# A change to a kernel

A Trainium2 kernel in raw Bass. Each change is traced through the code before it is run; then its result is given, and at the end why.

## The inputs

From the reference program:

~~~python
kernel_name = 'mk_seq_preln_d4_jaxref_r8_bd7ac8'
~~~

The reference program's inputs, by name, type and shape:

~~~text
L0_attn_hidden_states: float32 [8, 512, 128]
L0_attn_q_proj_w: float32 [128, 128]
L0_attn_k_proj_w: float32 [128, 128]
L0_attn_v_proj_w: float32 [128, 128]
L0_attn_b_proj_w: float32 [4, 128]
L0_attn_q_conv_w: float32 [128, 4]
L0_attn_k_conv_w: float32 [128, 4]
L0_attn_v_conv_w: float32 [128, 4]
L0_attn_fir_short_w: float32 [4, 32, 5]
L0_attn_fir_long_w: float32 [4, 32, 64]
L0_attn_fuse_w1: float32 [128, 144]
L0_attn_fuse_b1: float32 [128]
L0_attn_fuse_w2: float32 [4, 128]
L0_attn_fuse_b2: float32 [4]
L0_attn_logit_temp: float32 [1]
L0_attn_res_scale_short: float32 [1]
L0_attn_res_scale_long: float32 [1]
L0_attn_o_norm_w: float32 [32]
L0_attn_o_proj_w: float32 [128, 128]
L0_ffn_Wr: float32 [128, 8]
L0_ffn_br: float32 [8]
L0_ffn_W1: float32 [8, 128, 512]
L0_ffn_W2: float32 [8, 512, 128]
L1_attn_Wq: float32 [4, 128, 128]
L1_attn_Wk: float32 [4, 128, 128]
L1_attn_Wv: float32 [4, 128, 128]
L1_attn_Wo: float32 [4, 128, 128]
L1_attn_bo: float32 [4, 128]
L1_attn_ln1_g: float32 [4, 128]
L1_attn_ln1_b: float32 [4, 128]
L1_attn_W1: float32 [4, 128, 512]
L1_attn_b1: float32 [4, 512]
L1_attn_W2: float32 [4, 512, 128]
L1_attn_b2: float32 [4, 128]
L1_attn_ln2_g: float32 [4, 128]
L1_attn_ln2_b: float32 [4, 128]
L1_ffn_gate_w: float32 [8, 128]
L1_ffn_ln_gamma: float32 [128]
L1_ffn_ln_beta: float32 [128]
L1_ffn_fc1s: float32 [8, 512, 128]
L1_ffn_b1s: float32 [8, 512]
L1_ffn_fc2s: float32 [8, 128, 512]
L1_ffn_b2s: float32 [8, 128]
L2_attn_ln1_g: float32 [128]
L2_attn_ln1_b: float32 [128]
L2_attn_ln2_g: float32 [128]
L2_attn_ln2_b: float32 [128]
L2_attn_rms_in_w: float32 [128]
L2_attn_Wq: float32 [128, 128]
L2_attn_Wk: float32 [128, 128]
L2_attn_Wv: float32 [128, 256]
L2_attn_conv_q_w: float32 [128, 4]
L2_attn_conv_k_w: float32 [128, 4]
L2_attn_conv_v_w: float32 [256, 4]
L2_attn_Wa: float32 [128, 4]
L2_attn_dt_bias: float32 [4]
L2_attn_A_log: float32 [4]
L2_attn_Wb: float32 [128, 4]
L2_attn_Wg: float32 [128, 256]
L2_attn_o_norm_w: float32 [64]
L2_attn_Wo: float32 [256, 128]
L2_attn_W2: float32 [128, 128]
L2_attn_b2: float32 [128]
L2_ffn_wqkv: float32 [2, 128, 1536]
L2_ffn_q_scale: float32 [2, 64]
L2_ffn_k_scale: float32 [2, 64]
L2_ffn_wo: float32 [2, 512, 128]
L2_ffn_ln_g: float32 [2, 128]
L2_ffn_ln_b: float32 [2, 128]
L2_ffn_w1: float32 [2, 128, 682]
L2_ffn_b1: float32 [2, 682]
L2_ffn_w2: float32 [2, 341, 128]
L2_ffn_b2: float32 [2, 128]
L3_attn_W_write: float32 [128, 128]
L3_attn_W_read: float32 [128, 128]
L3_attn_decay: float32 []
L3_attn_log_alpha: float32 []
L3_ffn_Wgate: float32 [128, 8]
L3_ffn_bgate: float32 [8]
L3_ffn_W1: float32 [8, 128, 256]
L3_ffn_b1: float32 [8, 256]
L3_ffn_W2: float32 [8, 128, 256]
L3_ffn_b2: float32 [8, 256]
L3_ffn_Wg: float32 [8, 256, 256]
L3_ffn_bg: float32 [8, 256]
L3_ffn_Wl: float32 [8, 256, 256]
L3_ffn_bl: float32 [8, 256]
L3_ffn_W3: float32 [8, 256, 128]
L3_ffn_b3: float32 [8, 128]
~~~

## The kernel

This version passes the check below. Parts that the changes do not touch are left out, as marked.

~~~python
from contextlib import ExitStack
import numpy as np
import concourse.bass as bass
from concourse import mybir
F32, BF16 = mybir.dt.float32, mybir.dt.bfloat16
ALU = mybir.AluOpType
ACT = mybir.ActivationFunctionType
AX = mybir.AxisListType.X
P = 128
BATCH, SEQ, DIM = 8, 512, 128
TILES = SEQ // P
BANK = 512
LANES = 2
LANE_BANKS = 4
# ... lines 15 to 19 left out
class View:
    def __init__(self, steps, unit, strict):
        self.steps, self.unit, self.strict = steps, unit, strict
    def step(self, name=None):
        s = self.steps
        s.count += 1
        if name is not None:
            s.marks[self.unit, name] = s.count
        return s.sem, 1
    def mark(self, name):
        self.steps.marks[self.unit, name] = self.steps.count
    def at(self, name):
        if self.strict:
            return self.steps.sem, self.steps.marks[self.unit, name]
        return self.steps.sem, 1
    def last(self):
        return self.steps.sem, max(self.steps.count, 1)
class Note:
    def then_inc(self, sem, value):
        return self
# ... lines 40 to 45 left out
    def wait_ge(self, sem, value):
        if self.passed.get(sem.name, 0) < value:
            self.passed[sem.name] = value
            if self.real is not None:
                self.real.wait_ge(sem, value)
# ... lines 51 to 75 left out
        self.copy = real.copy if on else noted
# ... lines 77 to 91 left out
class Unit:
    def __init__(self, run, stage, b, before=None):
        self.b, self.lane, self.stage, self.before, self.after, self.previous = b, b % LANES, stage, before, None, None
# ... lines 95 to 97 left out
        self.rows, self.psum = slice(b * TILES, (b + 1) * TILES), run.psum[self.lane]
        self.pe, self.act, self.dve, self.pool = (View(run.steps[e, self.lane], (stage, b), run.strict)
                                                  for e in ("PE", "ACT", "DVE", "POOL"))
class Run:
    def __init__(self, nc, sems, marks, banks):
        on = nc is not None
        self.strict, self.banks, self.c = on, banks, None
# ... lines 105 to 122 left out
        for engine in (self.pe, self.act, self.dve, self.pool):
            self.meet(engine)
    def weights_landed(self, name):
        for engine in (self.pe, self.act, self.dve, self.pool):
# ... lines 127 to 165 left out
        tensor, at = piece[0], piece[1]
# ... lines 167 to 173 left out
    where, cols, at = {}, [], 0
# ... lines 175 to 183 left out
    def __init__(self, tensor, where, at=0):
        self.tensor, self.where, self.at = tensor, where, at
    def __call__(self, name, rows=None, cols=None):
        at, r, c = self.where[name]
# ... lines 188 to 239 left out
        self.tensor, self.where, at = tensor, {}, 0
# ... lines 241 to 277 left out
def turn(pe, u, c, bank, blocks, name, rows=P):
# ... lines 279 to 295 left out
    step = 1
# ... lines 297 to 339 left out
        for at in range(0, ROOM // P, BLANK_ROWS):
# ... lines 341 to 346 left out
        at = BATCH * TILES * picks
        self.chunk_row, self.chunk_expert = (run.indices[:, at + n * self.n:at + (n + 1) * self.n] for n in range(2))
        self.earlier, self.ones = (arena.take(P // 2).bitcast(BF16) for _ in range(2))
# ... lines 350 to 352 left out
        self.more, self.before = arena.take(EXPERTS, MOST_CHUNKS), arena.take(EXPERTS, EXPERTS)
# ... lines 354 to 466 left out
    rows, part, at = spread.rearrange("(t p) d -> p t d", p=P), Y.shape[1] // ROW_BUFFERS, []
# ... lines 468 to 472 left out
HEADS, DK = 4, 32
SMALL, QUARTERS = 32, 4
SMALL_LEVELS = 5
INVERTED = 2 * HEADS
# ... lines 477 to 481 left out
def every_head(mask):
    return mask.unsqueeze(1).broadcast_to([P, HEADS, P])
def every_chunk(mask):
    return mask.unsqueeze(1).broadcast_to([P, 2, P])
def pair_of(bank):
    return bank[:, :].rearrange("p (c a n) -> p c a n", c=2, a=2)
# ... lines 488 to 495 left out
def quarter(i):
    return slice(i * SMALL, (i + 1) * SMALL)
def half_of(g):
    return slice(2 * g * SMALL, 2 * (g + 1) * SMALL)
def delta_phases(pair):
    names = [f"score{pair}"]
# ... lines 502 to 507 left out
class Delta:
    def __init__(self, c, arena, dv, scaled):
        self.c, self.dv, self.width = c, dv, HEADS * dv
        self.NT, self.AT, self.X, self.XT, self.T1 = (arena.take(2, HEADS, P) for _ in range(5))
# ... lines 512 to 515 left out
        self.strict = arena.take(INVERTED, 2 * SMALL)
        self.strict_half = [self.strict[:, :, n * SMALL:(n + 1) * SMALL] for n in range(2)]
        self.part = blocks(whole(self.T1)[:, 0:small], SMALL)
        self.x_half, self.part_half = (blocks(whole(v)[:, 2 * small:], 2 * SMALL) for v in (self.X, self.T1))
        self.NT8, self.XT8 = (v.rearrange("p c h n -> p (c h) n") for v in (self.NT, self.XT))
        self.U = [arena.take(HEADS, dv) for _ in range(2)]
        self.S, self.gain = arena.take(HEADS * dv), arena.take(HEADS * dv)
        self.own = c(f"blocks{dv}")
        self.qS = arena.take(HEADS, dv) if scaled else None
    def score_pe(self, pe, u, pair, kT, kbq):
        for hh in range(HEADS):
# ... lines 527 to 531 left out
            made.then_inc(*u.pe.step(f"score{pair}_{hh}"))
        yield f"score{pair}"
    def start_dve(self, dve, u):
        dve.memset(self.XT, 0.0).then_inc(*u.dve.step())
        dve.memset(self.strict, 0.0).then_inc(*u.dve.step("strict_cleared"))
    def levels_pe(self, pe, u, pair, between):
        b = u.banks
        for n in range(1, SMALL_LEVELS):
            pe.wait_ge(*u.dve.at(f"x{pair}_{n - 1}"))
            if n == 1:
                pe.wait_ge(*u.act.at(f"strict{pair}"))
            for m in range(INVERTED):
                for g in map(half_of, range(2)):
                    made = pe.matmul(b[2][g, m * SMALL:(m + 1) * SMALL], self.strict[g, m, :], self.x[g, m, :])
# ... lines 546 to 550 left out
            for m in range(INVERTED):
                for q in map(quarter, range(QUARTERS)):
                    made = pe.matmul(packed(b[3][q, m * half:(m + 1) * half], n), self.part[q, m, :],
                                     odd_blocks(self.xt[q, m, :], n))
            made.then_inc(*u.pe.step(f"right{pair}_{n}"))
            next(between, None)
            yield f"right{pair}_{n}"
        pe.wait_ge(*u.dve.at(f"x{pair}_{SMALL_LEVELS - 1}"))
        for m in range(INVERTED):
            for i in (0, 2):
                made = pe.matmul(b[2][quarter(i + 1), m * SMALL:(m + 1) * SMALL], self.NT8[quarter(i), m, quarter(i + 1)],
                                 self.x[quarter(i), m, :])
        made.then_inc(*u.pe.step(f"left{pair}_5"))
        next(between, None)
        yield f"left{pair}_5"
        pe.wait_ge(*u.act.at(f"part{pair}_5"))
        pe.wait_ge(*u.dve.at(f"part{pair}_5"))
        for m in range(INVERTED):
            for i in (0, 2):
                made = pe.matmul(b[3][quarter(i), m * SMALL:(m + 1) * SMALL], self.part[quarter(i + 1), m, :],
                                 self.xt[quarter(i + 1), m, :])
        made.then_inc(*u.pe.step(f"right{pair}_5"))
        next(between, None)
        yield f"right{pair}_5"
        half = 2 * SMALL
        pe.wait_ge(*u.act.at(f"joined{pair}"))
        for m in range(INVERTED):
            made = pe.transpose(b[0][0:half, m * half:(m + 1) * half], self.XT8[0:half, m, 0:half],
                                self.c("ident", rows=(0, half), cols=(0, half)))
        made.then_inc(*u.pe.step(f"turned{pair}"))
        next(between, None)
        yield f"turn{pair}"
        pe.wait_ge(*u.act.at(f"x_half{pair}"))
        for m in range(INVERTED):
            made = pe.matmul(b[2][half:P, m * half:(m + 1) * half], self.NT8[0:half, m, half:P], self.x_half[0:half, m, :])
        made.then_inc(*u.pe.step(f"left{pair}_6"))
        next(between, None)
        yield f"left{pair}_6"
        pe.wait_ge(*u.act.at(f"part_half{pair}"))
        pe.wait_ge(*u.dve.at(f"joined{pair}"))
        for m in range(INVERTED):
            made = pe.matmul(b[3][0:half, m * half:(m + 1) * half], self.part_half[half:P, m, :], self.XT8[half:P, m, half:P])
# ... lines 593 to 601 stand in the diff
            yield f"left{pair}_{n}"
            yield f"right{pair}_{n}"
        act.wait_ge(*u.dve.at(f"xt{pair}_{SMALL_LEVELS - 1}"))
        for i in (0, 1):
            act.copy(self.XT8[quarter(i), :, quarter(i)], self.xt[quarter(i)]).then_inc(*u.act.step())
        act.wait_ge(*u.pe.at(f"left{pair}_5"))
        act.copy(self.part[quarter(1)], of_heads(b[2], INVERTED * SMALL, SMALL)[quarter(1)]).then_inc(*u.act.step(f"part{pair}_5"))
        for i in (2, 3):
            act.copy(self.XT8[quarter(i), :, quarter(i)], self.xt[quarter(i)]).then_inc(*u.act.step())
        yield f"left{pair}_5"
        act.wait_ge(*u.pe.at(f"right{pair}_5"))
        act.mul(self.XT8[quarter(0), :, quarter(1)], of_heads(b[3], INVERTED * SMALL, SMALL)[quarter(0)], -1.0).then_inc(
            *u.act.step(f"joined{pair}"))
        yield f"right{pair}_5"
        act.wait_ge(*u.pe.at(f"turned{pair}"))
        act.copy(self.x_half[0:half], of_heads(b[0], BANK, half)[0:half]).then_inc(*u.act.step(f"x_half{pair}"))
        yield f"turn{pair}"
        act.wait_ge(*u.pe.at(f"left{pair}_6"))
        act.copy(self.part_half[half:P], of_heads(b[2], BANK, half)[half:P]).then_inc(*u.act.step(f"part_half{pair}"))
        yield f"left{pair}_6"
        yield f"right{pair}_6"
    def level0_dve(self, dve, u, pair):
        dve.wait_ge(*u.act.at(f"strict{pair}"))
        dve.tensor_tensor(self.part, *self.strict_half, ALU.add).then_inc(*u.dve.step())
        dve.wait_ge(*u.dve.last())
        dve.tensor_tensor(self.part, self.part, per_tile(self.c("small0"), INVERTED), ALU.mult).then_inc(*u.dve.step())
        dve.wait_ge(*u.dve.last())
        dve.tensor_tensor(self.xt, per_tile(self.c("small_ident"), INVERTED), self.part, ALU.subtract).then_inc(*u.dve.step())
        dve.wait_ge(*u.dve.last())
        dve.transpose(self.x_columns, self.xt_columns).then_inc(*u.dve.step(f"x{pair}_0"))
    def levels_dve(self, dve, u, pair, between):
        b, half = u.banks, 2 * SMALL
        for n in range(1, SMALL_LEVELS):
            next(between, None)
            dve.wait_ge(*u.pe.at(f"left{pair}_{n}"))
            dve.tensor_tensor(self.part, of_heads(b[2], INVERTED * SMALL, SMALL), per_tile(self.c(f"small{n}"), INVERTED),
                              ALU.mult).then_inc(*u.dve.step(f"part{pair}_{n}"))
            yield f"left{pair}_{n}"
            next(between, None)
            dve.wait_ge(*u.pe.at(f"right{pair}_{n}"))
# ... lines 642 to 650 left out
        dve.tensor_copy(self.part[quarter(3)], of_heads(b[2], INVERTED * SMALL, SMALL)[quarter(3)]).then_inc(
# ... lines 652 to 655 left out
        dve.tensor_scalar(self.XT8[quarter(2), :, quarter(3)], of_heads(b[3], INVERTED * SMALL, SMALL)[quarter(2)], -1.0, None,
# ... lines 657 to 670 left out
    def values_pe(self, pe, u, chunk, vb):
# ... lines 672 to 674 left out
        for hh in range(HEADS):
# ... lines 676 to 686 left out
L0_ATTN_GROUPS = TILES * HEADS
def layout_l0_attn(w):
    bc = lambda v: np.broadcast_to(np.reshape(v, (1, -1)), (P, np.size(v)))
    stat_w = np.zeros((HEADS, 32, P), np.float32)
    stat_w[:, :L0_ATTN_STATS, :] = w["fuse_w1"][:, DIM:].T[None]
    return [("q", w["q_proj_w"].T), ("k", w["k_proj_w"].T), ("v", w["v_proj_w"].T), ("beta", w["b_proj_w"].T),
# ... lines 693 to 697 left out
            ("o_norm", np.tile(w["o_norm_w"], HEADS)[:, None]), ("o", w["o_proj_w"].T),
# ... lines 699 to 707 left out
class L0AttnLane:
    def __init__(self, c, arena, vT, shortT, vearly, vrow):
# ... lines 710 to 712 left out
        self.before = {name: arena.take(L0_ATTN_CONV - 1 + SEQ) for name in "qkv"}
        self.stat_rows = arena.take(TILES, HEADS, 32)
        self.z, self.zT = arena.take(TILES, P), arena.take(SEQ)
        self.qrow, self.krow, self.vb, self.kb, self.drow, self.kT = (arena.take(TILES, P) for _ in range(6))
        self.kbq, self.beta = arena.take(TILES, 2, P), arena.take(TILES, HEADS)
# ... lines 718 to 728 left out
class L0Attn:
# ... lines 730 to 762 left out
        act.activation(self.low, self.low, ACT.Exp).then_inc(*u.act.step("temp_exp"))
        act.wait_ge(*u.dve.at("temp_rest"))
        act.activation(self.temp_inv, self.one_more, ACT.Ln).then_inc(*u.act.step("temp_log"))
    def pe(self, pe, u):
        m, b, w, c = self.lanes[u.lane], u.banks, self.w, self.c
        d = m.delta
        yield "stats"
        pe.wait_ge(*u.dve.at("rows"))
        turn(pe, u, c, b[0], tiles_of(m.z), "z_turned")
        yield "features"
        pe.wait_ge(*u.act.at("zT"))
        for n, name in enumerate("vkq"):
            pe.matmul(b[1 + n][:, :], w(name), m.zT).then_inc(*u.pe.step(name))
        for t in range(TILES):
            made = pe.matmul(b[0][:, t * HEADS:(t + 1) * HEADS], m.zT[:, cols_of(t)], w("beta"))
        made.then_inc(*u.pe.step("beta"))
        yield "project"
        yield "convolve"
        for n, name in enumerate("vkq"):
            pe.wait_ge(*u.act.at(f"{name}_shaped"))
            turn(pe, u, c, b[1 + n], columns_of(m.shaped[name]), f"{name}_rows")
        turn(pe, u, c, b[0], [m.vT[:, t * P:(t + 1) * P] for t in range(TILES)], "v_early")
        yield "rows"
        pe.wait_ge(*u.act.at("v_early"))
        pe.wait_ge(*u.act.at("q_rows"))
        pe.matmul(b[3][:, :], w("fuse_hidden"), m.zT).then_inc(*u.pe.step("held"))
        pe.wait_ge(*u.dve.at("ready"))
        pe.wait_ge(*u.act.at("beta"))
        turn(pe, u, c, b[0], tiles_of(m.krow), "kT")
        turn(pe, u, c, b[1], tiles_of(m.kb), "kbT")
        turn(pe, u, c, b[2], tiles_of(m.qrow), "qT")
        yield "keys"
        if u.lane == 0:
            self.products = self.products_pe(pe, u)
        products = self.products
        for pair in range(CHUNKS // 2):
            if pair == 0:
                pe.wait_ge(*u.act.at("keyed"))
                pe.wait_ge(*u.act.at("held"))
            else:
# ... lines 803 to 808 stand in the diff
                if chunk > 0:
                    d.carry_pe(pe, u, chunk, m.kbq)
                    yield f"carry{chunk}"
                    pe.wait_ge(*u.act.at(f"got{chunk - 1}"))
                else:
                    pe.wait_ge(*u.dve.at("cleared"))
                    pe.wait_ge(*self.first(u).dve.at("filtered"))
                d.values_pe(pe, u, chunk, chunk_heads(m.vb, chunk))
                pe.matmul(b[2][:, 0:P], m.kbq[:, chunk, 1, :], d.S, start=True, stop=False)
                yield f"u{chunk}"
                pe.wait_ge(*u.act.at(f"values{chunk}"))
                pe.matmul(b[3][:, 0:P], m.krow[:, chunk, :], all_heads(d.U[j])).then_inc(*u.pe.step(f"added{chunk}"))
                for hh in range(HEADS):
                    made = pe.matmul(b[2][:, hh * DK:(hh + 1) * DK], d.AT[:, j, hh, :], d.U[j][:, hh, :], start=False,
                                     stop=hh == HEADS - 1)
                made.then_inc(*u.pe.step(f"out{chunk}"))
                yield f"out{chunk}"
        pe.wait_ge(*u.dve.at(f"state{CHUNKS - 1}"))
        turn(pe, u, c, b[0], columns_of(m.shortT), "short_rows")
        yield "branches"
        yield "squares"
        pe.wait_ge(*u.act.at("lengths"))
        pe.wait_ge(*u.act.at(f"got{CHUNKS - 1}"))
        turn(pe, u, c, b[2], [m.stat_rows[:, t].rearrange("p h c -> p (h c)") for t in range(TILES)], "statT")
        yield "statistics"
        pe.wait_ge(*u.act.at("statT"))
        for hh in range(HEADS):
            part = (DK * hh, DK * hh + DK)
            pe.matmul(b[hh][:, :], w("fuse_stats", rows=part), m.shortT[part[0]:part[1], :]).then_inc(*u.pe.step(f"gate{hh}"))
        yield "gate"
        for hh in range(HEADS):
            pe.wait_ge(*u.act.at(f"hidden{hh}"))
            made = pe.matmul(b[0][DK * hh:DK * hh + DK, :], w("fuse_w2"), m.hidden[hh])
        made.then_inc(*u.pe.step("logit_rows"))
        yield "hidden"
        pe.wait_ge(*u.act.at("logit_rows"))
        turn(pe, u, c, b[1], columns_of(m.shortT), "logits")
        yield "logits"
        yield "softmax"
        yield "mix"
# ... lines 849 to 851 left out
        pe.wait_ge(*u.act.at("oT"))
        for t in range(TILES):
            made = pe.matmul(b[1][:, cols_of(t)], m.longT[:, cols_of(t)], w("o"))
        made.then_inc(*u.pe.step("projected"))
        yield "end"
    def act(self, act, u):
        m, b, w = self.lanes[u.lane], u.banks, self.w
        d = m.delta
        yield "stats"
        act.wait_ge(*u.pe.at("z_turned"))
        act.copy(m.zT, b[0][:, :]).then_inc(*u.act.step("zT"))
        yield "features"
        for n, name in enumerate("vkq"):
            act.wait_ge(*u.pe.at(name))
            act.copy(m.before[name][:, L0_ATTN_CONV - 1:], b[1 + n][:, :]).then_inc(*u.act.step(f"{name}_moved"))
        act.wait_ge(*u.pe.at("beta"))
        act.activation(m.beta, b[0][:, 0:L0_ATTN_GROUPS].rearrange("p (t h) -> p t h", h=HEADS), ACT.Sigmoid).then_inc(
            *u.act.step("beta"))
        yield "project"
        for name in "vkq":
            act.wait_ge(*u.dve.at(f"{name}_convolved"))
            act.activation(m.shaped[name], m.conv[name], ACT.Silu).then_inc(*u.act.step(f"{name}_shaped"))
        yield "convolve"
        for n, name in enumerate("vkq"):
            act.wait_ge(*u.pe.at(f"{name}_rows"))
            act.copy(flat(m.rows[name]), b[1 + n][:, :]).then_inc(*u.act.step(f"{name}_rows"))
        act.wait_ge(*u.pe.at("v_early"))
        act.copy(flat(m.vearly), b[0][:, :]).then_inc(*u.act.step("v_early"))
        act.wait_ge(*u.act.last())
        act.activation(flat(m.vb), flat(m.krow), ACT.Square).then_inc(*u.act.step("k_squares"))
        act.activation(flat(m.kb), flat(m.qrow), ACT.Square).then_inc(*u.act.step("q_squares"))
        act.wait_ge(*u.dve.at("sums"))
        act.activation(m.rn, m.ss, ACT.Sqrt).then_inc(*u.act.step("norms"))
        yield "rows"
        act.wait_ge(*u.pe.at("kT"))
        act.copy(flat(m.kT), b[0][:, :]).then_inc(*u.act.step("kT"))
        for n, name in enumerate(("kbT", "qT")):
            act.wait_ge(*u.pe.at(name))
            act.copy(m.kbq[:, :, n, :], by_tile(b[1 + n])).then_inc(*u.act.step("keyed"))
        act.wait_ge(*u.pe.at("held"))
# ... lines 892 to 902 stand in the diff
                if chunk > 0:
                    yield f"carry{chunk}"
                d.values_act(act, u, chunk)
                yield f"u{chunk}"
                act.wait_ge(*u.pe.at(f"out{chunk}"))
                act.copy(chunk_heads(m.drow, chunk), of_heads(b[2], P, DK)).then_inc(*u.act.step(f"got{chunk}"))
                yield f"out{chunk}"
        act.wait_ge(*u.pe.at("short_rows"))
        act.copy(flat(m.qrow), b[0][:, :]).then_inc(*u.act.step("short_rows"))
        yield "branches"
        act.wait_ge(*u.act.last())
        act.wait_ge(*self.first(u).dve.at("filtered"))
        for n, src in enumerate(m.branches):
            act.activation(m.squares[n], flat(src), ACT.Square).then_inc(*u.act.step(f"squares{n}"))
        act.wait_ge(*u.dve.at("statistics"))
        act.activation(m.lengths, m.lengths, ACT.Sqrt).then_inc(*u.act.step("lengths"))
        yield "squares"
        act.wait_ge(*u.pe.at("statT"))
        act.copy(m.shortT, b[2][:, :]).then_inc(*u.act.step("statT"))
        yield "statistics"
        for hh in range(HEADS):
            act.wait_ge(*u.dve.at(f"summed{hh}"))
            act.activation(m.hidden[hh], m.hidden[hh], ACT.Gelu).then_inc(*u.act.step(f"hidden{hh}"))
        yield "gate"
        act.wait_ge(*u.pe.at("logit_rows"))
        act.copy(m.shortT, b[0][:, :]).then_inc(*u.act.step("logit_rows"))
        yield "hidden"
        act.wait_ge(*u.dve.at("centred"))
        act.activation(m.logits, m.logits, ACT.Exp, scale=self.temp_inv).then_inc(*u.act.step("powers"))
        yield "logits"
        act.wait_ge(*u.dve.at("mixed"))
        act.activation(m.squares[0], flat(m.qrow), ACT.Square).then_inc(*u.act.step("mixed_squares"))
        yield "softmax"
        act.wait_ge(*u.dve.at("mixed_sums"))
        act.activation(m.ss[:, 1, :], m.ss[:, 0, :], ACT.Sqrt).then_inc(*u.act.step("mixed_norms"))
        yield "mix"
        act.wait_ge(*u.pe.at("oT"))
        act.activation(m.longT, b[0][:, :], ACT.Identity, scale=w("o_norm")).then_inc(*u.act.step("oT"))
        yield "out"
        yield "end"
# ... lines 943 to 949 left out
        for at in range(0, P, L0_ATTN_GROUP):
# ... lines 951 to 972 left out
        for _ in range(L0_ATTN_WAIT):
# ... lines 974 to 979 left out
                for a in range(2):
                    rows = self.lrows[a * L0_ATTN_LONG:(a + 1) * L0_ATTN_LONG, :, :, hh * DK:(hh + 1) * DK]
                    dve.tensor_copy(rows, made[:, a]).then_inc(*u.dve.step("filtered"))
                yield
    def dve(self, dve, u):
        m, b, w, c, x = self.lanes[u.lane], u.banks, self.w, self.c, self.X[:, u.rows, :]
        d = m.delta
        norm_stats(dve, u, x, m.norm, LN_EPS, "shifted")
        yield "stats"
        norm_rows(dve, u, x, m.z, m.norm, "root", "rows")
        yield "features"
        yield "project"
        for name in "vkq":
            dve.wait_ge(*u.act.at(f"{name}_moved"))
            src, dst = m.before[name], m.conv[name]
            dve.tensor_scalar(dst, src[:, 0:SEQ], w(f"{name}_conv", cols=(0, 1)), None, ALU.mult).then_inc(*u.dve.step())
            for j in range(1, L0_ATTN_CONV):
                dve.wait_ge(*u.dve.last())
                dve.scalar_tensor_tensor(dst, src[:, j:j + SEQ], w(f"{name}_conv", cols=(j, j + 1)), dst, ALU.mult,
                                         ALU.add).then_inc(*u.dve.step(f"{name}_convolved"))
        yield "convolve"
        dve.wait_ge(*u.act.at("k_squares"))
        dve.tensor_reduce(m.ss[:, 0, :], heads_of(m.vb), AX, ALU.add).then_inc(*u.dve.step())
        dve.wait_ge(*u.act.at("q_squares"))
        dve.tensor_reduce(m.ss[:, 1, :], heads_of(m.kb), AX, ALU.add).then_inc(*u.dve.step("sums"))
        by_beta = over(m.beta.rearrange("p t h -> p (t h)"), DK)
        dve.wait_ge(*u.dve.last())
        dve.tensor_tensor(heads_of(m.vb), heads_of(m.vrow), by_beta, ALU.mult).then_inc(*u.dve.step("vb"))
        dve.wait_ge(*u.act.at("norms"))
        dve.reciprocal(m.rn, m.rn).then_inc(*u.dve.step())
        dve.wait_ge(*u.dve.last())
        dve.tensor_tensor(heads_of(m.krow), heads_of(m.krow), over(m.rn[:, 0, :], DK), ALU.mult).then_inc(*u.dve.step())
        dve.tensor_tensor(heads_of(m.qrow), heads_of(m.qrow), over(m.rn[:, 1, :], DK), ALU.mult).then_inc(*u.dve.step())
        dve.wait_ge(*u.dve.last())
        dve.tensor_tensor(heads_of(m.kb), heads_of(m.krow), by_beta, ALU.mult).then_inc(*u.dve.step("ready"))
        yield "rows"
        dve.memset(d.S, 0.0).then_inc(*u.dve.step("cleared"))
        if u.lane == 0:
            self.filters = self.filters_dve(dve, u)
        filters = self.filters
# ... lines 1020 to 1026 stand in the diff
            yield f"score{pair}"
            yield from d.levels_dve(dve, u, pair, filters)
            for chunk in (2 * pair, 2 * pair + 1):
                if chunk > 0:
                    rest = chunk_heads(m.vb, chunk)
                    dve.wait_ge(*u.pe.at(f"carry{chunk}"))
                    dve.tensor_tensor(rest, rest, of_heads(b[1], d.width, DK), ALU.subtract).then_inc(*u.dve.step(f"rest{chunk}"))
                    yield f"carry{chunk}"
                yield f"u{chunk}"
                dve.wait_ge(*u.pe.at(f"added{chunk}"))
                dve.tensor_tensor(d.gain, b[3][:, 0:P], d.own, ALU.mult).then_inc(*u.dve.step())
                dve.wait_ge(*u.dve.last())
                dve.tensor_tensor(d.S, d.S, d.gain, ALU.add).then_inc(*u.dve.step(f"state{chunk}"))
                yield f"out{chunk}"
        for _ in filters:
            pass
        yield "branches"
        self.statistics_dve(dve, u)
        yield "squares"
        yield "statistics"
        dve.wait_ge(*u.act.at("held"))
        for hh in range(HEADS):
            dve.wait_ge(*u.pe.at(f"gate{hh}"))
            dve.tensor_tensor(m.hidden[hh], b[hh][:, :], m.zT, ALU.add).then_inc(*u.dve.step(f"summed{hh}"))
        yield "gate"
        yield "hidden"
        dve.wait_ge(*u.pe.at("logits"))
        dve.tensor_tensor(m.logits, b[1][:, :].rearrange("p (g c) -> p g c", c=DK)[:, :, 0:4],
                          per_tile(w("fuse_b2"), L0_ATTN_GROUPS), ALU.add).then_inc(*u.dve.step())
        dve.wait_ge(*u.dve.last())
        dve.tensor_reduce(m.most, m.logits, AX, ALU.max).then_inc(*u.dve.step())
        dve.wait_ge(*u.dve.last())
        dve.tensor_tensor(m.logits, m.logits, over(m.most, 4), ALU.subtract).then_inc(*u.dve.step("centred"))
        yield "logits"
        self.mix_dve(dve, u)
        yield "softmax"
        m1, m2 = m.ss[:, 0, :], m.ss[:, 1, :]
        dve.wait_ge(*u.act.at("mixed_squares"))
        dve.tensor_reduce(m1, heads_of(m.vb), AX, ALU.add).then_inc(*u.dve.step())
        dve.wait_ge(*u.dve.last())
# ... lines 1067 to 1125 left out
        for pair in range(CHUNKS // 2):
# ... lines 1127 to 1241 left out
        logits, at = self.logits[:, u.half, :], self.sort.where[:, 0, u.half]
# ... lines 1243 to 1337 left out
    for n, at in enumerate(back_sp(run.sp, run, run.drams["spread"], Y)):
# ... lines 1339 to 1408 left out
class L1Attn:
# ... lines 1410 to 1422 left out
    def pe(self, pe, u):
# ... lines 1424 to 1432 left out
        for pair, bank in enumerate((b[3], b[0])):
# ... lines 1434 to 1438 left out
        for r in range(2):
# ... lines 1440 to 1446 left out
            yield f"scores{r}"
# ... lines 1448 to 1497 left out
    def scores_pe(self, pe, u, r):
        m, b = self.lanes[u.lane], u.banks
        for hh in range(L1_ATTN_LOCAL):
            pe.matmul(b[hh][:, :], self.masks("ident"), self.masks("later" if r else "first"), start=True, stop=False)
        for j in range(2):
            t = 2 * r + j
            for hh in range(L1_ATTN_LOCAL):
                part, lo = slice(32 * hh, 32 * hh + 32), 0 if t else P
                pe.matmul(b[hh][:, 2 * j * P + lo:2 * (j + 1) * P], m.qT[part, cols_of(t)],
                          m.kT[part, t * P - P + lo:(t + 1) * P], start=False, stop=j == 1).then_inc(*u.pe.step(f"scores{r}_{hh}"))
# ... lines 1508 to 1510 left out
        for hh in range(L1_ATTN_LOCAL):
            pe.matmul(b[hh][:, 0:3 * P], self.masks("ident"), self.masks("turned"), start=True, stop=False)
        for hh in range(L1_ATTN_LOCAL):
# ... lines 1514 to 1516 left out
        for hh in range(L1_ATTN_LOCAL):
# ... lines 1518 to 1552 left out
    def act(self, act, u):
# ... lines 1554 to 1562 left out
        for pair, bank in enumerate((b[3], b[0])):
# ... lines 1564 to 1570 left out
        for r in range(2):
            yield f"scores{r}"
# ... lines 1573 to 1602 left out
    def dve(self, dve, u):
# ... lines 1604 to 1608 left out
        for pair, bank in enumerate((b[3], b[0])):
# ... lines 1610 to 1623 left out
        for r in range(2):
            if r == 0:
                self.features_dve(dve, u)
            for hh in range(L1_ATTN_LOCAL):
                dve.wait_ge(*u.pe.at(f"scores{r}_{hh}"))
                dve.tensor_reduce(m.top[r][:, :, hh, L1_ATTN_HD], b[hh][:, :].rearrange("p (t c) -> p t c", t=2), AX, ALU.max,
                                  negate=True).then_inc(*u.dve.step(f"top{r}"))
            yield f"scores{r}"
# ... lines 1632 to 1705 left out
    def pool(self, pool, u):
# ... lines 1707 to 1714 left out
        for r in range(2):
            for phase in ("scores", "top", "turned", "attend"):
# ... lines 1717 to 1760 left out
class L1Entry:
    def __init__(self, run, w, arena, X, rows, scores):
        self.run, self.c, self.w, self.X, self.rows, self.scores = run, run.c, w, X, rows, scores
# ... lines 1764 to 1778 left out
    def act(self, act, u):
# ... lines 1780 to 1787 left out
        if u.before:
            act.wait_ge(*u.before.dve.at("scores"))
# ... lines 1790 to 1793 left out
    def dve(self, dve, u):
# ... lines 1795 to 1808 left out
        dve.tensor_scalar(self.scores[:, :, u.rows], m.tanh.rearrange("p t e -> p e t"), 1.0, 0.5, ALU.add, ALU.mult).then_inc(
            *u.dve.step("scores"))
# ... lines 1811 to 1821 left out
    def store_sp(self, sp, units):
        run, by_row = self.run, lambda dram: dram.rearrange("(t p) c -> p t c", p=P)
        for u in units:
            sp.wait_ge(*u.dve.at("y"))
            sp.wait_ge(*u.dve.at("scores"))
# ... lines 1827 to 1829 left out
class L1Choice:
    def __init__(self, run, w, arena, scores):
        self.c, self.w, self.scores, self.banks = run.c, w, scores, run.banks
# ... lines 1833 to 1836 left out
        self.earlier, self.ones = (arena.take(P // 2).bitcast(BF16) for _ in range(2))
# ... lines 1838 to 1861 left out
    def dve(self, dve, u, entered):
        b, scores, above = self.banks, self.scores, self.above
        for one in entered:
            dve.wait_ge(*one.dve.at("scores"))
        thirds = lambda v: v.rearrange("p (k e) -> p k e", e=EXPERTS)
        for n in range(L1_FFN_BITS // 2):
# ... lines 1868 to 1872 left out
            for k in range(3):
                at = slice(k * EXPERTS, (k + 1) * EXPERTS)
                dve.tensor_tensor(self.flags[:, at, :], scores, over(self.cand[:, at], L1_FFN_ALL), ALU.is_ge).then_inc(*u.dve.step())
# ... lines 1876 to 1885 left out
        dve.tensor_tensor(by_expert(0), scores, over(self.thr, L1_FFN_ALL), ALU.is_gt).then_inc(*u.dve.step())
        dve.tensor_tensor(by_expert(1), scores, over(self.thr, L1_FFN_ALL), ALU.is_equal).then_inc(*u.dve.step("equal"))
# ... lines 1888 to 2045 left out
def stage_l1_ffn(run, w, arena, X):
    rows, scores, whole = arena.take(L1_FFN_ALL, L1_FFN_ROW), arena.take(EXPERTS, L1_FFN_ALL), Unit(run, "l1_choice", 0)
    entry, batches = L1Entry(run, w, arena, X, rows, scores), units_of(run, ["l1_entry"])
    choice = L1Choice(run, w, arena, scores)
# ... lines 2050 to 2070 left out
L2_ATTN_VAL = HEADS * L2_ATTN_DV
L2_ATTN_GROUPS = TILES * HEADS
# ... lines 2073 to 2081 left out
class L2AttnLane:
    def __init__(self, c, arena):
        self.norm, self.delta = Norm(arena), Delta(c, arena, L2_ATTN_DV, True)
        self.before = [arena.take(L2_ATTN_CONV - 1 + SEQ) for _ in range(2)]
# ... lines 2086 to 2089 left out
        self.gt, self.gtm = arena.take(2, HEADS, P), arena.take(2, HEADS, P)
        self.conv = [all_heads(v) for v in (self.gt[:, 0], self.gt[:, 1], self.gtm[:, 0], self.gtm[:, 1])]
        self.steps = [self.a, self.delta.T1[:, 0]]
        self.beta, self.g, self.log = (arena.take(TILES, HEADS) for _ in range(3))
        self.low, self.one_more, self.rest = (arena.take(TILES, HEADS) for _ in range(3))
# ... lines 2095 to 2100 left out
class L2Attn:
    def __init__(self, run, w, arena, X):
        self.run, self.c, self.w, self.X = run, run.c, w, X
        self.rate = arena.take(HEADS)
# ... lines 2105 to 2114 left out
    def pe(self, pe, u):
# ... lines 2116 to 2162 left out
        for pair in range(CHUNKS // 2):
# ... lines 2164 to 2172 left out
            for j in range(2):
# ... lines 2174 to 2186 left out
                for hh in range(HEADS):
# ... lines 2188 to 2209 left out
    def act(self, act, u):
# ... lines 2211 to 2222 left out
        act.activation(m.beta, ab[:, :, HEADS:8], ACT.Sigmoid).then_inc(*u.act.step("beta"))
# ... lines 2224 to 2229 left out
        act.wait_ge(*u.dve.at("rate_rest"))
        act.activation(m.log, m.one_more, ACT.Ln).then_inc(*u.act.step("rate_log"))
        for n in (2, 3):
            act.wait_ge(*u.pe.at(f"project{n}"))
            act.wait_ge(*u.dve.at(f"convolved{n - 2}"))
            act.copy(m.before[n - 2][:, L2_ATTN_CONV - 1:], b[n][:, :]).then_inc(*u.act.step(f"moved{n}"))
        for n in range(2):
            act.wait_ge(*u.pe.at(f"gate{n}"))
            act.activation(m.gates[:, 2 * n:2 * n + 2, :], b[n][:, :].rearrange("p (t n) -> p t n", n=L2_ATTN_VAL),
                           ACT.Silu).then_inc(*u.act.step(f"gate{n}"))
        for n in range(4):
            act.wait_ge(*u.dve.at(f"convolved{n}"))
            act.activation(m.conv[n], m.conv[n], ACT.Silu).then_inc(*u.act.step(f"shaped{n}"))
        yield "convolve"
        act.wait_ge(*u.pe.at("decays"))
        act.activation(m.dec, b[2][:, 0:2 * L2_ATTN_GROUPS + TILES], ACT.Exp).then_inc(*u.act.step("decays"))
        yield "decays"
        for n in range(2):
            act.wait_ge(*u.pe.at(f"rows{2 + n}"))
            act.copy(m.vrow[:, :, n * P:(n + 1) * P], by_tile(b[n])).then_inc(*u.act.step(f"v_rows{n}"))
        for n, dst in enumerate((m.qrow, m.krow)):
            act.wait_ge(*u.pe.at(f"rows{n}"))
            act.copy(flat(dst), b[2 + n][:, :]).then_inc(*u.act.step(f"rows{n}"))
        act.wait_ge(*u.act.last())
        act.activation(m.kb, m.qrow, ACT.Square).then_inc(*u.act.step("squares0"))
        act.activation(m.kT, m.krow, ACT.Square).then_inc(*u.act.step("squares1"))
        act.wait_ge(*u.dve.at("sums"))
        act.activation(m.rn, m.ss, ACT.Sqrt).then_inc(*u.act.step("norms"))
        yield "rows"
        act.wait_ge(*u.pe.at("kT"))
        act.copy(flat(m.kT), b[0][:, :]).then_inc(*u.act.step("kT"))
        for n, name in enumerate(("kbT", "qT")):
            act.wait_ge(*u.pe.at(name))
            act.copy(m.kbq[:, :, n, :], by_tile(b[1 + n])).then_inc(*u.act.step("keyed"))
        yield "keys"
        for pair in range(CHUNKS // 2):
            for j in range(2):
                act.wait_ge(*u.pe.at(f"between{pair}_{j}"))
                if pair > 0:
                    act.wait_ge(*u.dve.at(f"x{pair - 1}_0"))
# ... lines 2270 to 2276 stand in the diff
                if chunk > 0:
                    yield f"carry{chunk}"
                d.values_act(act, u, chunk)
                yield f"u{chunk}"
                yield f"out{chunk}"
        act.wait_ge(*u.dve.at(f"got{CHUNKS - 1}"))
        act.activation(m.vrow, m.orow, ACT.Square).then_inc(*u.act.step("out_squares"))
        act.wait_ge(*u.dve.at("out_sums"))
        act.activation(m.rn[:, 0, :], m.ss[:, 0, :], ACT.Sqrt).then_inc(*u.act.step("out_norms"))
        yield "squares"
        for n in range(2):
            act.wait_ge(*u.pe.at(f"oT{n}"))
            act.activation(m.conv[n], b[n][:, :], ACT.Identity, scale=w("o_norm")).then_inc(*u.act.step(f"oT{n}"))
        yield "out rows"
        yield "out"
        act.wait_ge(*u.pe.at("a2_turned"))
        act.activation(m.hT, b[3][:, :], ACT.Identity, bias=w("ln2_b"), scale=w("ln2_g")).then_inc(*u.act.step("hT2"))
        yield "norm"
        act.wait_ge(*u.dve.at("biased2"))
        act.activation(m.a, m.a, ACT.Gelu).then_inc(*u.act.step("gelu"))
        yield "end"
    def convolve_dve(self, dve, u, n):
        m, w = self.lanes[u.lane], self.w
        taps, src, dst = L2_ATTN_CONVS[n][2], m.before[n % 2], m.conv[n]
        dve.wait_ge(*u.act.at(f"moved{n}"))
        dve.tensor_scalar(dst, src[:, 0:SEQ], w(taps, cols=(0, 1)), None, ALU.mult).then_inc(*u.dve.step())
        for j in range(1, L2_ATTN_CONV):
            dve.wait_ge(*u.dve.last())
            dve.scalar_tensor_tensor(dst, src[:, j:j + SEQ], w(taps, cols=(j, j + 1)), dst, ALU.mult, ALU.add).then_inc(
                *u.dve.step(f"convolved{n}"))
    def dve(self, dve, u):
        m, b, w, c, x = self.lanes[u.lane], u.banks, self.w, self.c, self.X[:, u.rows, :]
        d = m.delta
        norm_stats(dve, u, x, m.norm, LN_EPS, "shifted")
        yield "stats"
        norm_rows(dve, u, x, m.z, m.norm, "root", "rows")
        dve.wait_ge(*u.dve.last())
        norm_stats(dve, u, m.z, m.norm, LN_EPS, "shifted_again")
        yield "again"
        norm_rows(dve, u, m.z, m.a, m.norm, "root_again", "a")
# ... lines 2317 to 2330 left out
        dve.tensor_tensor(m.g, ab[:, :, 0:HEADS], per_tile(w("dt"), TILES), ALU.add).then_inc(*u.dve.step("biased"))
# ... lines 2332 to 2346 left out
        dve.wait_ge(*u.dve.last())
        dve.tensor_tensor(m.g, m.g, per_tile(self.rate, TILES), ALU.mult).then_inc(*u.dve.step())
        dve.wait_ge(*u.dve.last())
        dve.tensor_copy(m.wide.rearrange("p (g d) -> p g d", d=DK), over(m.gflat, DK)).then_inc(*u.dve.step("wide"))
        self.convolve_dve(dve, u, 2)
        self.convolve_dve(dve, u, 3)
        yield "convolve"
        yield "decays"
        for n, squares in enumerate((m.kb, m.kT)):
            dve.wait_ge(*u.act.at(f"squares{n}"))
            dve.tensor_reduce(m.ss[:, n, :], heads_of(squares), AX, ALU.add).then_inc(*u.dve.step())
            dve.wait_ge(*u.dve.last())
            factor = float(DK) if n == 0 else 1.0
            dve.tensor_scalar(m.ss[:, n, :], m.ss[:, n, :], factor, factor * 1e-6, ALU.mult, ALU.add).then_inc(
                *u.dve.step("sums"))
        dve.wait_ge(*u.act.at("v_rows1"))
        dve.tensor_tensor(heads_of(m.vrow, L2_ATTN_DV), heads_of(m.vrow, L2_ATTN_DV), over(m.by_beta, L2_ATTN_DV),
                          ALU.mult).then_inc(*u.dve.step())
        dve.wait_ge(*u.act.at("norms"))
        dve.reciprocal(m.rn, m.rn).then_inc(*u.dve.step())
        dve.wait_ge(*u.dve.last())
        dve.tensor_tensor(heads_of(m.krow), heads_of(m.krow), over(m.rn[:, 1, :], DK), ALU.mult).then_inc(*u.dve.step())
        dve.tensor_tensor(heads_of(m.qrow), heads_of(m.qrow), over(m.rn[:, 0, :], DK), ALU.mult).then_inc(*u.dve.step())
        dve.wait_ge(*u.dve.last())
        dve.tensor_tensor(heads_of(m.kb), heads_of(m.krow), over(m.by_beta, DK), ALU.mult).then_inc(*u.dve.step("ready"))
        yield "rows"
        dve.memset(d.S, 0.0).then_inc(*u.dve.step("cleared"))
        dve.wait_ge(*u.act.at("keyed"))
        dve.tensor_tensor(heads_of(m.krow), heads_of(m.krow), over(m.to_end, DK), ALU.mult).then_inc(*u.dve.step("weighed"))
        yield "keys"
        for pair in range(CHUNKS // 2):
            for j in range(2):
                dve.tensor_tensor(m.steps[j].rearrange("p t n -> p t n"), every_head(c("tri_incl")),
                                  over(m.g[:, 2 * pair + j, :], P), ALU.mult).then_inc(*u.dve.step(f"steps{pair}_{j}"))
            for j in range(2):
                dve.wait_ge(*u.act.at(f"between{pair}_{j}"))
                dve.tensor_tensor(m.gtm[:, j], m.gt[:, j], every_head(c("tri_incl")), ALU.mult).then_inc(*u.dve.step())
            dve.wait_ge(*u.dve.last())
            yield f"between{pair}"
            for hh in range(HEADS):
# ... lines 2387 to 2392 stand in the diff
            d.level0_dve(dve, u, pair)
            yield f"score{pair}"
            yield from d.levels_dve(dve, u, pair, iter(()))
            for chunk in (2 * pair, 2 * pair + 1):
                if chunk > 0:
                    rest, part = chunk_heads(m.vrow, chunk, d.dv), d.gain.rearrange("p (h d) -> p h d", d=d.dv)
                    dve.wait_ge(*u.pe.at(f"carry{chunk}"))
                    dve.wait_ge(*u.dve.last())
                    dve.tensor_tensor(part, of_heads(b[1], d.width, d.dv),
                                      over(m.from_start[:, chunk * HEADS:(chunk + 1) * HEADS], d.dv), ALU.mult).then_inc(*u.dve.step())
                    dve.wait_ge(*u.dve.last())
                    dve.tensor_tensor(rest, rest, part, ALU.subtract).then_inc(*u.dve.step(f"rest{chunk}"))
                    yield f"carry{chunk}"
                dve.wait_ge(*u.pe.at(f"carried{chunk}"))
                dve.wait_ge(*u.dve.last())
                dve.tensor_tensor(d.qS, of_heads(b[2], d.width, d.dv), over(m.from_start[:, chunk * HEADS:(chunk + 1) * HEADS], d.dv),
                                  ALU.mult).then_inc(*u.dve.step())
                yield f"u{chunk}"
                dve.wait_ge(*u.pe.at(f"added{chunk}"))
                dve.tensor_tensor(d.gain, b[3][:, 0:d.width], d.own, ALU.mult).then_inc(*u.dve.step())
                dve.wait_ge(*u.dve.last())
                dve.scalar_tensor_tensor(d.S, d.S, m.whole[:, chunk:chunk + 1], d.gain, ALU.mult, ALU.add).then_inc(
                    *u.dve.step(f"state{chunk}"))
                dve.wait_ge(*u.pe.at(f"out{chunk}"))
                dve.tensor_tensor(chunk_heads(m.orow, chunk, d.dv), d.qS, of_heads(b[0], d.width, d.dv), ALU.add).then_inc(
                    *u.dve.step(f"got{chunk}"))
                yield f"out{chunk}"
        dve.wait_ge(*u.act.at("out_squares"))
        dve.tensor_reduce(m.ss[:, 0, :], heads_of(m.vrow, L2_ATTN_DV), AX, ALU.add).then_inc(*u.dve.step())
        dve.wait_ge(*u.dve.last())
        dve.tensor_scalar(m.ss[:, 0, :], m.ss[:, 0, :], 1.0 / L2_ATTN_DV, 1e-6, ALU.mult, ALU.add).then_inc(
            *u.dve.step("out_sums"))
        dve.tensor_tensor(m.orow, m.orow, m.gates, ALU.mult).then_inc(*u.dve.step())
        dve.wait_ge(*u.act.at("out_norms"))
        dve.reciprocal(m.rn[:, 0, :], m.rn[:, 0, :]).then_inc(*u.dve.step())
        dve.wait_ge(*u.dve.last())
        dve.tensor_tensor(heads_of(m.orow, L2_ATTN_DV), heads_of(m.orow, L2_ATTN_DV), over(m.rn[:, 0, :], L2_ATTN_DV),
                          ALU.mult).then_inc(*u.dve.step("normed"))
        yield "squares"
        yield "out rows"
# ... lines 2433 to 2458 left out
        for pair in range(CHUNKS // 2):
# ... lines 2460 to 2519 left out
class L2Ffn:
# ... lines 2521 to 2549 left out
    def pe(self, pe, u):
# ... lines 2551 to 2575 left out
        yield "scores"
# ... lines 2577 to 2618 left out
    def scores_pe(self, pe, u, t, group):
        m = self.lanes[u.lane]
        at, lo = self.keys_of(t)
        both = [bank[:, 0:2 * (L2_FFN_SPAN - lo)].rearrange("p (j c) -> p j c", j=2) for bank in u.banks[0:2]]
        for side in range(2):
            pe.matmul(both[side], self.masks("ident"), per_tile(self.masks("band")[:, lo:L2_FFN_SPAN], 2), start=True, stop=False)
        for j in range(2):
            for side in range(2):
                part = slice(64 * side, 64 * side + 64)
                pe.matmul(both[side][:, j, :], m.qT[part, 2 * group + j, cols_of(t)], m.kT[part, 2 * group + j, at],
                          start=False, stop=j == 1).then_inc(*u.pe.step(f"scores{t}_{group}_{side}"))
# ... lines 2630 to 2654 left out
    def act(self, act, u):
# ... lines 2656 to 2673 left out
        yield "scores"
# ... lines 2675 to 2716 left out
    def dve(self, dve, u):
# ... lines 2718 to 2745 left out
        yield "scores"
# ... lines 2747 to 2797 left out
    def softmax_dve(self, dve, u, t, group):
        m, lo = self.lanes[u.lane], self.keys_of(t)[1]
        span = L2_FFN_SPAN - lo
        for side in range(2):
            dve.wait_ge(*u.pe.at(f"scores{t}_{group}_{side}"))
# ... lines 2803 to 2808 left out
    def pool(self, pool, u):
# ... lines 2810 to 2817 left out
        yield "scores"
# ... lines 2819 to 2980 left out
        at, n = L3_FFN_PARTS[name]
# ... lines 2982 to 2998 left out
        self.high, self.both = arena.take(HALF), arena.take(HALF)
# ... lines 3000 to 3075 left out
        at, n = L3_FFN_PARTS[name]
# ... lines 3077 to 3089 left out
        for name, bank in (("two", b[2]), ("one", b[1])):
# ... lines 3091 to 3095 left out
        for name, bank in (("gate", b[0]), ("lin", b[1])):
# ... lines 3097 to 3197 left out
    for n, (_, _, stage) in enumerate(STAGES):
# ... lines 3199 to 3209 left out
def build(nc, x, consts, consts_at, packs, places, drams):
    ctx = ExitStack()
    with ctx:
        def sbuf(name, columns):
            return ctx.enter_context(nc.sbuf_tensor(name, [P, columns], F32))
        psum = [ctx.enter_context(nc.psum_tensor(f"banks_lane{lane}", [P, LANE_BANKS * BANK], F32)) for lane in range(LANES)]
        banks = [psum[b // LANE_BANKS][:, (b % LANE_BANKS) * BANK:(b % LANE_BANKS + 1) * BANK] for b in range(8)]
# ... lines 3217 to 3233 left out
        for engines in (None, nc):
            run = Run(engines, sems, marks, banks)
            run.c, run.psum, run.masks = Weights(C, consts_at), psum, Masks(masks)
# ... lines 3237 to 3242 left out
    for prefix, layout, _ in STAGES:
        own = {k[len(prefix):]: np.asarray(v) for k, v in inputs.items() if k.startswith(prefix)}
        a, at = pack(layout(own))
# ... lines 3246 to 3269 left out
~~~

## The check

Each version is built for the chip and then run in the instruction-level simulator with its race detector on. The run must end, and the outputs must be finite and agree with the reference within bounds. A version can fail by a data race, a semaphore race, a deadlock, NaN or inf, wrong values, a read of memory that it has not written, or a refusal by the build. The simulator fills memory that was never written with NaN and refuses most reads of bytes that still belong to an earlier tile.

## Change 1, to the kernel above

~~~diff
--- before.py
+++ after.py
@@ -593,9 +593,10 @@
         made.then_inc(*u.pe.step(f"right{pair}_6"))
         next(between, None)
         yield f"right{pair}_6"
-    def strict_act(self, act, u, pair):
+    def strict_act(self, act, u, pair, scores):
         for i in range(QUARTERS):
-            act.copy(self.strict_half[i % 2][quarter(i)], self.NT8[quarter(i), :, quarter(i)]).then_inc(*u.act.step(f"strict{pair}"))
+            act.copy(self.strict_half[i % 2][quarter(i)].rearrange("p (c h) n -> p c h n", h=HEADS),
+                     scores[quarter(i), :, :, quarter(i)]).then_inc(*u.act.step(f"strict{pair}"))
     def levels_act(self, act, u, pair):
         b, half = u.banks, 2 * SMALL
         for n in range(1, SMALL_LEVELS):
@@ -803,6 +804,7 @@
                 pe.wait_ge(*u.act.at("got1"))
                 pe.wait_ge(*u.dve.at("state1"))
             yield from d.score_pe(pe, u, pair, m.kT, m.kbq)
+            pe.wait_ge(*u.act.at(f"nt{pair}"))
             yield from d.levels_pe(pe, u, pair, products)
             for j in range(2):
                 chunk = 2 * pair + j
@@ -892,11 +894,10 @@
         act.activation(m.zT, b[3][:, :], ACT.Identity, bias=w("fuse_b1")).then_inc(*u.act.step("held"))
         yield "keys"
         for pair in range(CHUNKS // 2):
-            for hh in range(HEADS):
-                act.wait_ge(*u.pe.at(f"score{pair}_{hh}"))
-                act.copy(d.NT[:, :, hh, :], pair_of(b[hh])[:, :, 0, :]).then_inc(*u.act.step(f"nt{pair}_{hh}"))
-            act.wait_ge(*u.act.last())
-            d.strict_act(act, u, pair)
+            act.wait_ge(*u.pe.at(f"score{pair}_{HEADS - 1}"))
+            d.strict_act(act, u, pair, u.psum[:, :].rearrange("p (h c a n) -> p c h a n", h=HEADS, c=2, a=2)[:, :, :, 0, :])
+            for hh in (2, 3, 0, 1):
+                act.copy(d.NT[:, :, hh, :], pair_of(b[hh])[:, :, 0, :]).then_inc(*u.act.step(f"nt{pair}"))
             yield f"score{pair}"
             yield from d.levels_act(act, u, pair)
             for chunk in (2 * pair, 2 * pair + 1):
@@ -1020,7 +1021,7 @@
         yield "keys"
         for pair in range(CHUNKS // 2):
             for hh in range(HEADS):
-                dve.wait_ge(*u.act.at(f"nt{pair}_{hh}"))
+                dve.wait_ge(*u.pe.at(f"score{pair}_{hh}"))
                 dve.tensor_tensor(d.AT[:, :, hh, :], pair_of(b[hh])[:, :, 1, :], every_chunk(c("tri_incl")),
                                   ALU.mult).then_inc(*u.dve.step())
             d.level0_dve(dve, u, pair)
@@ -2270,7 +2271,7 @@
                 act.activation(all_heads(m.gt[:, j]), b[2 + j][:, :], ACT.Exp).then_inc(*u.act.step(f"between{pair}_{j}"))
             yield f"between{pair}"
             act.wait_ge(*u.dve.at(f"nt{pair}"))
-            d.strict_act(act, u, pair)
+            d.strict_act(act, u, pair, d.NT)
             yield f"score{pair}"
             yield from d.levels_act(act, u, pair)
             for chunk in (2 * pair, 2 * pair + 1):
@@ -2387,6 +2388,7 @@
                 dve.wait_ge(*u.pe.at(f"score{pair}_{hh}"))
                 dve.tensor_tensor(d.NT[:, :, hh, :], pair_of(b[hh])[:, :, 0, :], m.gt[:, :, hh, :], ALU.mult).then_inc(
                     *u.dve.step(f"nt{pair}"))
+            for hh in range(HEADS):
                 dve.tensor_tensor(d.AT[:, :, hh, :], pair_of(b[hh])[:, :, 1, :], m.gtm[:, :, hh, :], ALU.mult).then_inc(
                     *u.dve.step())
             dve.wait_ge(*u.dve.last())
~~~

### Trace

1. The diff, hunk by hunk.
- `strict_act`: new argument `scores`; the destination `strict_half[i % 2][quarter(i)]` is viewed as `p c h n`; the source is `scores[quarter(i), :, :, quarter(i)]`.
- `L0Attn.pe`: new wait on the ACT mark `nt{pair}` between `score_pe` and `levels_pe`.
- `L0Attn.act`: one wait on PE `score{pair}_3`; `strict_act` reads `u.psum` (four banks); the `NT` copies follow in head order 2, 3, 0, 1 under one mark `nt{pair}`; `act.wait_ge(*u.act.last())` is removed.
- `L0Attn.dve`: the `AT` multiply waits on PE `score{pair}_{hh}` in place of ACT `nt{pair}_{hh}`; it reads bank `b[hh]`.
- `L2Attn.act`: passes `d.NT` as `scores`.
- `L2Attn.dve`: the `NT` and `AT` multiplies are split into two loops.

2. Shapes in `strict_act`. `strict` is `[P, 8, 64]`, so `strict_half[n]` is `[P, 8, 32]`, and a quarter rearranged with `h=4` is `[32, 2, 4, 32]`. The lane tensor has `LANE_BANKS * BANK` = 2048 columns; `(h c a n)` with 4, 2, 2 gives n = 2048 / 16 = 128 = P. After `[:, :, :, 0, :]` the view is `[P, 2, 4, 128]`, and the slice is `[32, 2, 4, 32]`. The shapes agree. Steps are c = 256, h = 512, n = 1 elements, all inside one partition row of 2048.

3. Does the new source hold the same values? The old source was `NT8`, index `(c h)`, filled by a plain `act.copy` from `pair_of(b[hh])[:, :, 0, :]`, which is column `c * 256 + n` of bank hh. The new view addresses `h * 512 + c * 256 + n`. `banks[b]` is `psum[b // 4][:, (b % 4) * 512 : ...]`, so head h lands on bank h of the lane. The line that sets `u.banks` is left out. For i = 1, c = 1, h = 2: partitions 32 to 63, columns 1024 + 256 + 32 = 1312 to 1343, which is bank 2, columns 288 to 319, the block the old path carried through `NT`. Values match in layer 0. In layer 2, `d.NT` is `[P, 2, 4, 128]` and the slice equals the old `NT8` slice element for element.

4. Legality: ScalarE may read PSUM, fp32, and writes SBUF. Each copy spans four banks on one quadrant with 256 elements per partition. The Trainium skill, "Advanced Engine Details and Errata", states that trn2 can read several PSUM banks in one instruction. The operand is legal.

5. Marks. `step(name)` overwrites `marks[unit, name]` on every call, so `nt{pair}` is the count after the fourth `NT` copy (hh = 1) and `strict{pair}` the count after the fourth strict copy. With ACT count A before the block: strict copies give A+1 to A+4, `NT` copies A+5 to A+8; `strict0` = A+4, `nt0` = A+8. The two removed uses of `nt{pair}_{hh}` are the only printed ones. Layer 2's `nt{pair}` is a DVE mark and is untouched by this name.

6. Are the scores written before ACT reads them? `act.wait_ge(*u.pe.at(f"score{pair}_3"))` waits on the increment attached to the last matmul of head 3; the lane's PE semaphore reaches that count only after all earlier increments, those of heads 0 to 2 included. The read after write is closed by that wait.

7. The removed `act.wait_ge(*u.act.last())` ordered the `NT` writes before the strict reads of `NT8`. `strict_act` in layer 0 no longer reads `NT`, so that dependency is gone with it. PE reads `NT8` at `left{pair}_5` and `left{pair}_6`; the new PE wait on A+8 precedes both.

8. Do PE writes to `b[2]`, `b[3]` overrun the readers? `levels_pe` first writes `b[2]` after `pe.wait_ge(nt{pair})`, which covers all eight ACT reads, and after `x{pair}_0`, a DVE count beyond the four `AT` multiplies. Both readers are finished before the overwrite.

9. Can the new PE wait deadlock? ACT needs only `score{pair}_3` to reach A+8, and PE issues that before `score_pe` yields. No printed line forms a cycle; the interleaving of lanes is left out.

10. ACT against DVE on the score banks, old code. DVE's read of `b[hh]` waited on `nt{pair}_{hh}`, the completion of ACT's only read of that bank. For hh = 0, ACT finished bank 0, then DVE read bank 0 while ACT read bank 1. The strict copies read SBUF. The two engines never shared a bank.

11. The same accesses, new code, pair 0. Let s0 < s1 < s2 < s3 be the PE counts of `score0_0` to `score0_3`.
- DVE: waits s0, reads bank 0, all 128 partitions, columns 128 to 255 and 384 to 511; then s1 and bank 1; s2 and bank 2; s3 and bank 3.
- ACT: waits s3, then reads quadrant 0 of banks 0 to 3, quadrant 1, quadrant 2, quadrant 3; then banks 2, 3, 0, 1 in full height.

Does any semaphore order these two streams? DVE's first wait on ACT in the block is `strict{pair}` in `level0_dve`, after all four `AT` multiplies. ACT's first wait on DVE is `xt{pair}_4` in `levels_act`, after all eight copies. Earlier waits (`norms`, `sums`) belong to the `rows` phase and precede every one of these reads. Nothing orders them.

12. The sharpest case is hh = 3: the count s3 releases both DVE's read of bank 3 on all four quadrants and ACT's first strict copy, which reads bank 3 on quadrant 0. The columns differ (a = 1 against a = 0) and both are reads. The Trainium skill, "PSUM — Partial Sum Buffer", states that a ScalarE read and a VectorE read on one bank and quadrant collide even at disjoint columns, raising `PSUM_COLLISION` and returning wrong data, and that guarding has to be by bank and quadrant. The order 2, 3, 0, 1 adds no semaphore. Pair 1 repeats the pattern with `score1_*`, as does each of the 8 batches. This is a bank conflict between unordered accesses.

13. Layer 2 split. `nt{pair}` is now the count after the fourth `NT` multiply, ahead of all `AT` multiplies; before, it fell inside the hh = 3 trip. ACT then reads `NT` in SBUF only, while DVE reads PSUM and writes `AT`, a different buffer. The second loop needs no PE wait, since the first has passed `score{pair}_3`. `dve.wait_ge(*u.dve.last())` and `x{pair}_0` still follow all `AT` work, so PE's overwrite of `b[2]` stays ordered. This hunk is sound.

14. Weighing. Shapes, values, marks and PE ordering close in steps 2 to 9 and 13. The fault in steps 11 and 12 is a missing order present on every schedule, first met in layer 0, pair 0, first batch. A refusal of the multi-bank operand is not supported by the printed lines. The version is expected to fail by a data race, the ACT and DVE bank conflict on the score banks.

Verdict before the run: it fails with a data race (chance of passing: 17 in 100).

### Result

The version failed with a data race.

~~~text
PsumBankConflict: PSUM bank conflict (core 0): DVE READ(banks_lane0) and the earlier Activation READ(banks_lane0) both use PSUM bank 0, partitions 0-31, and nothing orders them: the earlier instruction is Activation instruction #43 and engine DVE is only synchronized with Activation instructions through #36.
Prior Instruction I-6260 : ACT TensorCopy out=[dt.float32@weights_0_set+3904:[[8224, 128], [512, 2], [1, 128]]] in=[dt.float32@banks_lane0_set:[[2048, 128], [256, 2], [1, 128]]]  update:S[done_ACT_lane0]++1
Current Instruction I-7296 : DVE TensorTensor wait:S[done_PE_lane0]>=14 out=[dt.float32@weights_0_set+4928:[[8224, 128], [512, 2], [1, 128]]] in=[dt.float32@banks_lane0_set+128:[[2048, 128], [256, 2], [1, 128]], dt.float32@constants_set+323:[[3081, 128], [0, 2], [1, 128]]] op=AluOpType.mult  update:S[done_DVE_lane0]++1
~~~

## Trying a fix

Steps 11 and 12 found this. Activation #43, A+7 with A = 36, copies head 0 of NT from bank 0; DVE's AT multiply waits only for done_PE_lane0>=14 and knows Activation through #36. DVE must wait for ACT's last score read, mark nt{pair}.

~~~diff
--- before.py
+++ after.py
@@ -1022,5 +1022,5 @@
         for pair in range(CHUNKS // 2):
             for hh in range(HEADS):
-                dve.wait_ge(*u.pe.at(f"score{pair}_{hh}"))
+                dve.wait_ge(*u.act.at(f"nt{pair}"))
                 dve.tensor_tensor(d.AT[:, :, hh, :], pair_of(b[hh])[:, :, 1, :], every_chunk(c("tri_incl")),
                                   ALU.mult).then_inc(*u.dve.step())
~~~

The count nt{pair} follows all four strict copies and all four NT copies, so every DVE score read comes after every ACT one. ACT itself waited for score{pair}_3, which carries the PE order to DVE. ACT needs nothing from DVE before that count, so no cycle appears. The strict copies stay first and direct from PSUM. The remaining risk is a conflict with left-out filter or lane code, and it looks small. Chance of passing: 88 in 100.

The patched version passed the check.

The run confirms that the ACT wait orders the score reads and that the direct strict copies give right values; the patched version was not run on a chip. The patch cures the fault. It gives up the early start of DVE's `AT` reads, and head 0 waits for one more `NT` copy than its bank needs. So DVE need not wait for ACT's last score read at every head: per-head marks, with DVE also in order 2, 3, 0, 1, would keep some overlap; that form was not run. The numbers #36 and #43 in the message count Activation instructions, while A in step 5 is a count of one lane's semaphore, so the offset of seven carries over and the value 36 for A does not.

## Why change 1 failed

The rule is in the Trainium skill, "PSUM — Partial Sum Buffer": two engines must be ordered per bank and quadrant, reads included. Before the change, `dve.wait_ge(*u.act.at(f"nt{pair}_{hh}"))` kept DVE out of a bank until ACT had read it.

A chip would be harmed whenever the reads overlap: that page reports `PSUM_COLLISION` and mostly wrong read data. Not run on a chip.

The trace in hindsight. Step 11 decided it: neither stream waits on the other between the scores and `strict{pair}`.

Step 12 picked bank 3 as the sharpest pair; the message stops at bank 0, head 0, a pair that step 11 lists. The bank 3 pair had the same missing order, was not reported, and is ordered in the patched version by the same wait.

The build accepted the four-bank operand of step 4. The patched version keeps that operand, the PE wait of step 9 and the layer 2 split of step 13, and its pass settles them together, in the simulator only.

Left-out lines carried step 3 (`u.banks`), step 6 (the body of `score_pe`), step 8 (the banks that `products` writes) and step 9 (lane interleaving). The failing run stopped before any value was compared; the patched version reads the strict blocks through the view of step 3, and its outputs agreed with the reference within bounds.

To carry over. When a reader's wait is moved from another reader of a PSUM bank to the PE producer, check for each bank and quadrant that a semaphore still orders the ScalarE and VectorE accesses. Disjoint columns, read against read, and a permuted head order do not separate them.
